# A change to a kernel

A Trainium2 kernel in raw Bass for eight cores. Each change is traced through the code before it is run; then its result is given, and at the end why.

## The inputs

From the reference program:

~~~python
kernel_name = 'mk_decoder_postln_d2_seqx_r8_97d042'
~~~

The reference program's inputs, by name, type and shape, before any split over the cores:

~~~text
x: float32 [32, 100, 256]
ctx_512: float32 [32, 1444, 64]
L0_attn_Wq: float32 [256, 256]
L0_attn_bq: float32 [256]
L0_attn_Wk: float32 [256, 256]
L0_attn_bk: float32 [256]
L0_attn_Wv: float32 [256, 256]
L0_attn_bv: float32 [256]
L0_attn_Wo: float32 [256, 256]
L0_attn_bo: float32 [256]
L0_xattn_Wq: float32 [256, 256]
L0_xattn_Wkv_expand: float32 [512, 64]
L0_xattn_Wout: float32 [256, 256]
L0_ffn_W1: float32 [1024, 256]
L0_ffn_W2: float32 [256, 1024]
L1_attn_w_norm: float32 [256]
L1_attn_w_qkv: float32 [384, 256]
L1_attn_w_out: float32 [256, 256]
L1_xattn_Wq: float32 [2048, 256]
L1_xattn_w_kc_q: float32 [16, 128, 192]
L1_xattn_w_kc_kv: float32 [16, 128, 64]
L1_xattn_W_qr: float32 [16, 192, 64]
L1_xattn_W_kr: float32 [16, 64, 64]
L1_xattn_Wo: float32 [256, 2048]
L1_ffn_w_gate: float32 [1024, 256]
L1_ffn_w_up: float32 [1024, 256]
L1_ffn_w_down: float32 [256, 1024]
~~~

## The kernel

This version passes the check below. Parts that the changes do not touch are left out, as marked.

~~~python
from contextlib import ExitStack
import numpy as np
import concourse.bass as bass
from concourse import mybir
F32 = mybir.dt.float32
F16 = mybir.dt.float16
BF16 = mybir.dt.bfloat16
ALU = mybir.AluOpType
ACT = mybir.ActivationFunctionType
AX = mybir.AxisListType
P = 128
CORES = 8
BY_BATCH = ("x", "ctx_512")
SLOTS = 4
HALF = SLOTS // 2
D = 256
DC = D // P
FF = 1024
FC = FF // P
LAT = 64
H0, HD0 = 16, 16
H1, KV1, HD1 = 32, 8, 8
HX, KX, QX, RX = 16, 128, 192, 64
QH = QX // 2
NKEY = 1444
NCH = 12
# ... lines 27 to 34 left out
HPB = 4
VROWS = P // HPB
SUM_ROW = HD0
NPIECE = 3
WSCALE = 64.0
UH = 4
UNITS = HX // UH
PAIRS = NCH // 2
CPIECE = NCH // NPIECE
# ... lines 44 to 56 left out
    return next(g for g, group in enumerate(GROUPS) if stage in group)
# ... lines 58 to 64 left out
        for stage in GROUPS[g]:
# ... lines 66 to 77 left out
def shape_constants(T):
# ... lines 79 to 92 left out
    cos1 = np.tile(np.concatenate([c, c], 1), (1, H1 + KV1)).astype(np.float32)
    sin1 = np.tile(np.concatenate([-s, s], 1), (1, H1 + KV1)).astype(np.float32)
# ... lines 95 to 102 left out
def decoder_kernel(nc, a):
    B, T, _ = a["x"].shape
    assert B == SLOTS and T <= P and HPB * T <= 512
    UQ = UH * T
    HU = UQ // 2
    with ExitStack() as ctx:
        def sb(name, shape, dt=F32):
            return ctx.enter_context(nc.sbuf_tensor(name, shape, dt))
        sems = {}
        def sem(name):
            if name not in sems:
                sems[name] = ctx.enter_context(nc.semaphore(name))
            return sems[name]
        ident = sb("ident_sb", [P, P])
        ident_b = sb("ident_b", [P, P], BF16)
        ident_h = sb("ident_h", [P, P], F16)
        ident_m = sb("ident_m", [P, P], F16)
        ones = sb("ones", [P, P])
        mhalf = sb("mhalf", [P, 1])
# ... lines 122 to 127 stand in the diff
        rows1 = sb("rows1_sb", [P, P // PART1])
        picks0 = sb("picks0_sb", [P, HPB, HD0 + 1])
        picks1 = sb("picks1_sb", [P, HPB, HD1 + 1])
        cos1 = sb("cos1_sb", [T, (H1 + KV1) * HD1])
        sin1 = sb("sin1_sb", [T, (H1 + KV1) * HD1])
# ... lines 133 to 135 left out
        w_a0 = {k: w_a0_all[:, n] for n, k in enumerate(("Wq", "Wk", "Wv", "Wo"))}
# ... lines 137 to 141 left out
        w_f0a = sb("f0_W1", [P, DC, FF])
        w_f0b = sb("f0_W2", [P, FC, D])
        w_norm = sb("w_norm_sb", [T, D])
        NQKV = (H1 + 2 * KV1) * HD1
        w_qkv_i = sb("w_qkv_i", [P, DC, NQKV], BF16)
        w_out_i = sb("w_out_i", [P, DC, D], BF16)
        w_f1g, w_f1d = w_f0a, w_f0b
        w_f1u = w_a0_all[:].rearrange("p n c e -> p (n c e)").rearrange("p (c f) -> p c f", c=DC)
# ... lines 150 to 169 left out
        score_room = sb("scores", [P, SLOTS, HPB * T])
        scores = [score_room[0:T, j].rearrange("t (h k) -> t h k", h=HPB) for j in range(SLOTS)]
# ... lines 172 to 187 left out
        w_f1s = [[parts_room[:, (2 * n + low) * DC:(2 * n + low + 1) * DC, :] for low in range(2)] for n in range(2)]
# ... lines 189 to 199 left out
        keyT_hi = [b.bitcast(F16)[:, 0:NKEY] for b in hid_room]
        q_hl = [sb(f"q_hl{i}", [P, UQ], F16) for i in range(2)]
        q_hm = [sb(f"q_hm{i}", [LAT + 1, UQ], F16) for i in range(2)]
        q_odd = [sb(f"q_odd{i}", [P, HU], F16) for i in range(2)]
        pmax = sb("pmax", [T, UH, NPIECE])
# ... lines 205 to 219 left out
        def part(rows, *shape):
# ... lines 221 to 223 left out
            views = [r[0:rows, at:at + n] for r in room]
# ... lines 225 to 228 left out
        wq_h, kckv_h, woT_h = [[w[:, lo:hi] for w in w128_h]
                               for lo, hi in ((0, D), (D, D + LAT), (D + LAT, D + LAT + D))]
# ... lines 231 to 243 left out
        def group_keys(j):
            return rot[j][:, H1 * HD1:].rearrange("t (g d) -> t g d", g=KV1).unsqueeze(2)\
                .broadcast_to([T, KV1, H1 // KV1, HD1])
# ... lines 247 to 250 left out
                    (w_out, a["L1_attn_w_out"].rearrange("(c p) e -> p c e", p=P))]
        x0_loads = [(w_x0kv, a["L0_xattn_Wkv_expand"]),
                    (w_x0q, a["L0_xattn_Wq"].rearrange("(c p) e -> p c e", p=P)),
                    (w_x0o, a["L0_xattn_Wout"].rearrange("(c p) e -> p c e", p=P))]
        f0_loads = [(w_f0a, a["L0_ffn_W1"].rearrange("(c p) e -> p c e", p=P)),
                    (w_f0b, a["L0_ffn_W2"].rearrange("(c p) e -> p c e", p=P))]
        rotary_loads = [(cosx, a["cosx"]), (sinx, a["sinx"]), (cos1, a["cos1"]), (sin1, a["sin1"]),
                        (w_norm, a["L1_attn_w_norm"].to_broadcast([T, D]))]
        late_loads = [(w_f1g[:], a["L1_ffn_w_gate"].rearrange("(c p) e -> p c e", p=P)),
                      (w_f1u, a["L1_ffn_w_up"].rearrange("(c p) e -> p c e", p=P)),
                      (w_f1d[:], a["L1_ffn_w_down"].rearrange("(c p) e -> p c e", p=P))]
        ROTATE_AT = [FRONT[FRONT.index(first) + n] for first in (("x0", H0 // HPB - 1, "turn"), ("a1", 0, "turn"))
                     for n in range(4)]
        ROTATE_STEPS = range(6, 30, 3)
        ROUND_AT = "hid_b"
        PREP_FROM = "ln3"
        PREP_TO = "out_a1"
        PREP_SLOTS = (1, 3)
        prep_points = [(stage, j) for stage, j in front_order() if j in PREP_SLOTS
# ... lines 270 to 275 stand in the diff
            eng.wait_ge(sem(name), j * R + r + 1)
        step_count = {"vector_step": 0, "pool_step": 0}
        def after_step(eng, name):
            step_count[name] += 1
            eng.wait_ge(sem(name), step_count[name])
        def need_round(eng, name, j, r, R):
            eng.wait_ge(half_sem(name, j), r * HALF + j % HALF + 1)
        FILL = {"x0_pause": 1, "oT1": 1, "ln3": 1, "normed": 2, "quant_x": 3, "quant_xT": 1, "qkv1": 1, "rope": 2, "low1": 3,
                "qT1": 1, "kT1": 1, "kT1_pause": 4, ("a1", 0, "scores"): 2, ("a1", 0, "turn"): 2, ("a1", 1, "scores"): 2,
                "quant_o": 3, "out_a1": 2}
        FILL_TURN, FILL_QUERY, FILL_MAX, FILL_ROW, FILL_CHUNK = 4, 4, 2, 4, 4
        EARLY_KEYS = {(("a1", 2 * n, "values"), SLOTS - 1): n for n in range(NPIECE)}
# ... lines 288 to 292 left out
        def need_nth(eng, name, j, tag, tags):
            if tags is XNORMS:
                eng.wait_ge(sem(name), norm_order.index((tag, j, 0)) + 1)
            else:
                eng.wait_ge(half_sem(name, j), tags.index(tag) * HALF + j % HALF + 1)
        def norm_sem(name, j):
            return sem(name) if name.startswith("xnorm") else half_sem(name, j)
        NU = SLOTS * UNITS
        NPAIR = NU * PAIRS
        SUM_OPS = PAIRS
        def added(g):
            U, p = divmod(g, PAIRS)
# ... lines 305 to 311 stand in the diff
        FFN = [("gate", 0), ("up", 0), ("gate", 1), ("up", 1)]
        def between(U, p):
# ... lines 314 to 320 stand in the diff
                uses.append([(FFN[p - 2][0], j - 1, FFN[p - 2][1])])
            if u == 2 and 0 < j < SLOTS - 1 and p == 1:
                uses.append([("down", j - 1, 0)])
            if u == UNITS - 2 and p in KEYS_AT and j < SLOTS - 1:
                uses.append([("keys", j + 1, KEYS_AT.index(p))])
            if p == 0 and u == UNITS - 2 and j + 1 < SLOTS:
                uses.append([("turn", j + 1, 0)])
            return uses
        def unit_items(g):
            U, p = divmod(g, PAIRS)
# ... lines 331 to 364 stand in the diff
            ends = [("front_end", j, 0) for j in range(SLOTS)]
            return ends[:1] + [("turn", 0, 0)] + late + [("query", 0, 0)] + ends[1:] \
                + maxima_of(0, 0, MAXIMA) + [("row", 0, 0), ("query", 1, 0)] \
                + [("chunk", 0, 0), ("chunk", 1, 0)]
        def tail():
# ... lines 370 to 374 left out
        ITEMS = opening() + [x for g in range(NPAIR) for x in unit_items(g)] + tail()
        norm_order = [item for item in ITEMS if item[0] in XNORMS]
        USES = ("keys", "query", "max", "row", "sums", "out", "flip", "gate", "up", "down", "turn")
        numbers = {x: n for n, x in enumerate(x for x in ITEMS if x[0] in USES and x[:2] != ("turn", 0))}
        BY_ACT = ("row",)
        act_count = {x: n + 1 for n, x in enumerate(x for x in numbers if x[0] in BY_ACT)}
        dve_count = {x: n + 1 for n, x in enumerate(x for x in numbers if x[0] not in BY_ACT)}
        def released(eng, item):
            if item in act_count:
                eng.wait_ge(sem("act_read"), act_count[item])
            else:
                eng.wait_ge(sem("dve_read"), dve_count[item])
        switch = ITEMS.index(("front_end", SLOTS - 1, 0))
        before, last_in, bank_of, first_use = {}, {}, {}, {}
        held = None
        FIRST_QUERY = ("query", 0, 0)
        before[FIRST_QUERY], first_use[FIRST_QUERY], bank_of[FIRST_QUERY] = [], [], SCORE[:1]
        for at, item in enumerate(ITEMS):
            if item == FIRST_QUERY:
                continue
            if item in numbers and item not in bank_of or item[0] == "out_begin":
# ... lines 396 to 409 left out
        def _(sp):
            sp.dma_start(xf_room[:], a["x"].rearrange("b t d -> t b d")).then_inc(sem("x_in"), 16)
            sp.dma_start(ctx_head[:], a["ctx_512"][:, 0:T, :].rearrange("b t d -> t b d")).then_inc(sem("x_in"), 16)
            sp.dma_start(ident[:], a["ident"]).then_inc(sem("x_in"), 16)
            def load(pairs, name):
                for dst, src in pairs:
                    sp.dma_start(dst[:], src).then_inc(sem(name), 16)
# ... lines 417 to 420 left out
            def load_head(h):
                i = h % 2
                if h >= 2:
                    sp.wait_ge(sem("head_weights_used"), h - 1)
                for dst, src in ((w128_h[i], a["head_w128"][h]), (w96_h[i], a["head_w96"][h]), (w64_h[i], a["head_w64"][h])):
                    sp.dma_start(dst, src).then_inc(sem(f"head_weights{i}"), 16)
# ... lines 427 to 430 left out
            sp.wait_ge(sem("tables_set"), 1)
            full = (KP - 1) * NCH
            for j in range(SLOTS):
                sp.dma_start(ctx_tok[j][0:KP - 1, :, :], a["ctx_512"][j, 0:full, :].rearrange("(p c) d -> p c d", c=NCH))\
                    .then_inc(sem("ctx_in"), 16)
                sp.dma_start(ctx_tok[j][KP - 1:KP, 0:LASTK, :], a["ctx_512"][j, full:NKEY, :]
                             .rearrange("(p c) d -> p c d", c=LASTK)).then_inc(sem("ctx_in"), 16)
            for h in range(2, HX):
                load_head(h)
            for j in (HALF - 1, SLOTS - 1):
                need(sp, "out_f0", j)
            for dst, src in late_loads:
                sp.dma_start(dst, src).then_inc(sem("late_weights"), 16)
            def repeat_keys(j):
                for k in range(NPIECE):
                    sp.wait_ge(sem("key_again"), j * NPIECE + k + 1)
                    lo, hi = chunk_at(k * CPIECE), chunk_at((k + 1) * CPIECE)
                    sp.dma_start(keyT_hi[j][LAT:P, lo:hi], keyT_hi[j][0:LAT, lo:hi]).then_inc(sem("key_twice"), 16)
            sp.wait_ge(sem("key_ones"), 1)
            for j in range(1, SLOTS):
                need_round(sp, "a1_scores", j, H1 // HPB - 1, H1 // HPB)
                sp.dma_start(keyT_lo[j][LAT:LAT + 1, :], keyT_lo[0][LAT:LAT + 1, :]).then_inc(sem("ones_again"), 16)
            repeat_keys(1)
            for j in range(SLOTS):
                if j + 2 < SLOTS:
                    repeat_keys(j + 2)
                need(sp, "final", j)
                sp.dma_start(a["out"][j], y[j][:]).then_inc(sem("stored"), 16)
            sp.wait_ge(sem("stored"), 16 * B)
        @block.tensor
        def _(pe):
            def mm(out, lhsT, rhs, start=True, stop=True):
                return nc.tensor.matmul(out, lhsT, rhs, start=start, stop=stop)
# ... lines 464 to 466 left out
            def fill(n):
                for _ in range(2 * n):
                    mm(psum[:, ACC, 0:2 * P], ident_b[:], filler)
# ... lines 470 to 513 left out
            def attention_round(j, stage):
                tag, r, half = stage
                heads, groups, hd, picks = (H0, H0, HD0, picks0) if tag == "x0" else (H1, KV1, HD1, picks1)
# ... lines 517 to 550 left out
            def front(j, stage):
# ... lines 552 to 565 left out
                elif stage == "kv_x0":
# ... lines 567 to 570 left out
                    mm(bank[0:T, DC * T:DC * T + D], ctx_headT[j][:], w_x0kv[:, D:2 * D]).then_inc(sem("kv_x0"), 1)
# ... lines 572 to 594 left out
                elif stage in ("hid_a", "hid_b"):
                    second = stage == "hid_b"
# ... lines 597 to 601 left out
                    feature_major(bank, w_f0a, xT[j], range(second * HPB, (second + 1) * HPB)).then_inc(half_sem("hid0", j), 1)
                elif stage == "out_f0":
                    need(pe, "gelu", j)
                    project(bank[0:T, 0:D], hid[j], w_f0b, FC).then_inc(sem("out_f0"), 1)
# ... lines 606 to 626 left out
            def project_heads(out, j, first, end):
                pe.wait_ge(sem("unit_out"), j * UNITS + end * UNITS // (HX // 2))
# ... lines 629 to 648 left out
            def score_chunk(n):
                U, c = divmod(n, NCH)
                j = U // UNITS
                if c == 0:
# ... lines 653 to 656 left out
                    pe.wait_ge(sem("q_again"), U + 1)
# ... lines 658 to 663 left out
                mm(out, keyT_lo[j][:, at:at + K], q_hm[U % 2][:], False, True).then_inc(sem("chunk_scores"), 1)
            def value_pair(g):
                U, p = divmod(g, PAIRS)
                pe.wait_ge(sem("chunk_exp"), (2 * g + 2))
                if p == 0 and U >= 1:
                    pe.wait_ge(sem("context_copied"), U)
# ... lines 670 to 676 left out
            def walk(items):
                for item in items:
# ... lines 679 to 690 left out
                    elif what == "out_begin":
# ... lines 692 to 706 left out
                    elif what == "query":
                        j, u = divmod(i, UNITS)
                        if u < 2 and j == 0:
                            need(pe, "xT4_sb", j)
                        elif u < 2:
                            released(pe, ("turn", j, 0))
                        for pair in range(UH // 2):
                            h = u * UH + 2 * pair
                            last = split_product(out[:, pair * T:(pair + 1) * T],
                                                 [[score_w[:, low, c, h:h + 2, :].rearrange("p h l -> p (h l)")
                                                   for c in range(DC)] for low in range(2)], xTx[j])
                        last.then_inc(sem("work_ready"), 1)
                        if i == 0:
                            fill(FILL_QUERY)
# ... lines 721 to 734 stand in the diff
                    elif what == "row":
                        pe.wait_ge(sem("umax"), (i + 1))
                        for h in range(UH):
                            last = mm(out[LAT:LAT + 1, h * T:(h + 1) * T], umax[:, h:h + 1], ident_m[0:T, 0:T])
                        last.then_inc(sem("work_ready"), 1)
                    elif what == "sums":
# ... lines 741 to 743 left out
                        else:
                            pe.wait_ge(sem("prob_sum"), i * SUM_OPS + PAIRS - 2)
                            pe.wait_ge(sem("chunk_exp"), 2 * NPAIR)
                            parts = [psums[:, 0], psums[:, 1], prob[(NPAIR - 1) % 4][:, 0], prob[(NPAIR - 1) % 4][:, 1]]
                        for n, part_of in enumerate(parts):
                            K = KP if n < 2 else chunk_keys(NCH - 1)
                            for half in range(2):
                                last = mm(out[half * LAT:(half + 1) * LAT, 0:HU], ones[0:K, 0:LAT],
                                          part_of[0:K, half * HU:(half + 1) * HU], n == 0, n == len(parts) - 1)
# ... lines 753 to 758 left out
                    elif what in ("gate", "up"):
                        released(pe, ("flip", i, 0))
                        pe.wait_ge(sem("w_split"), SPLITS)
                        for n in range(HPB):
                            m = k * HPB + n
                            last = split_product(out[:, n * T:(n + 1) * T],
                                                 [[w[:, c, m * P:(m + 1) * P] for c in range(DC)] for w in w_f1s[what == "up"]],
                                                 xTf)
                        last.then_inc(sem("work_ready"), 1)
                    elif what == "down":
                        pe.wait_ge(sem("late_weights"), 16 * len(late_loads))
# ... lines 770 to 775 left out
            for stage, j in front_order():
                if (stage, j) == (ROUND_AT, 0):
                    pe.wait_ge(sem("wabs"), 1)
                    mm(psum[:, 3, 0:2], ones[:], wstat[:, 0:2]).then_inc(sem("wabs_sum"), 1)
# ... lines 780 to 788 left out
        def _(act):
            def run(out, in_, func=ACT.Copy, **kw):
                return nc.scalar.activation(out, in_, func, **kw)
            def measure_weights():
                act.wait_ge(sem("a1_weights"), 16 * len(a1_loads))
                run(wtmp, w_qkv[:], ACT.Abs, accum_out=wstat[:, 0:1]).then_inc(sem("wabs_qkv"), 1)
                act.wait_ge(sem("wabs_qkv"), 1)
                run(wtmp[:, :, 0:D], w_out[:], ACT.Abs, accum_out=wstat[:, 1:2]).then_inc(sem("wabs"), 1)
            def prepare_head(n):
# ... lines 798 to 800 left out
                if third == 0:
                    act.wait_ge(sem("qrkr"), h + 1)
                    run(qrkr[i].rearrange("p c d -> p (c d)"), psum[0:QH, 1, 0:2 * LAT]).then_inc(sem("qrkr_sb"), 1)
                elif third == 1:
                    act.wait_ge(sem("cqk"), h + 1)
                    run(cqk[i], psum[:, 1, 2 * LAT:3 * LAT]).then_inc(sem("cqk_sb"), 1)
# ... lines 807 to 815 left out
            def front(j, stage):
                bank = front_bank[j]
                if isinstance(stage, tuple):
                    tag, r, half = stage
                    R, hd = (H0 // HPB, HD0) if tag == "x0" else (H1 // HPB, HD1)
                    if half == "values":
                        need_round(act, tag + "_values", j, r, R)
                        run(outT[j], bank[:, PVC:PVC + T]).then_inc(half_sem(tag + "_outT", j), 1)
                    elif half != "scores":
                        need_round(act, tag + "_turned", j, r, R + 1)
                        if half == "turn":
                            run(probsT[j][:], bank[0:T, 0:HPB * T].rearrange("p (h t) -> p h t", h=HPB), ACT.Exp,
                                scale=hd ** -0.5).then_inc(half_sem(tag + "_exp", j), 1)
# ... lines 829 to 833 left out
                elif stage in ("xT0", "xT1", "oT1", "xT2"):
# ... lines 835 to 837 left out
                    run(xT[j][:], two(bank)).then_inc(sem(stage + "_sb"), 1)
                elif stage == "qk0":
                    need(act, "qk0", j)
                    for n, bias in enumerate((0, 1)):
                        for c in range(DC):
                            z = bank[:, (n * DC + c) * T:(n * DC + c + 1) * T]
                            run(expq[j][:, n, c, :], z, ACT.Exp, bias=b_a0[:, bias, c:c + 1])
                            last = run(reluq[j][:, n, c, :], z, ACT.Relu, bias=b_a0[:, bias, c:c + 1])
                    last.then_inc(sem("exp_relu"), 1)
                elif stage == "kv_x0":
                    need(act, "kv_x0", j)
                    act.wait_ge(sem("tables_set"), 1)
                    run(kT0[j][:], two(bank)).then_inc(sem("kT0"), 1)
                    run(vaug[j][:, :, 0:HD0], bank[0:T, DC * T:DC * T + D].rearrange("p (h d) -> p h d", h=H0))\
                        .then_inc(sem("x0_v"), 1)
                elif stage == "q_x0":
                    need(act, "q_x0", j)
                    run(qT[j][:], two(bank)).then_inc(sem("x0_qT"), 1)
                elif stage == "hid_b":
                    if j % 2 == 1:
                        for i in (j - 1, j):
                            need(act, "grid", i)
                            run(hid[i][:], hid[i][:], ACT.Gelu_apprx_tanh).then_inc(sem("gelu"), 1)
                elif stage == "normed":
                    need(act, "ln3", j)
                    run(normed[j][:], xf[j][:], ACT.Square, accum_out=stat[j][:, 10:11]).then_inc(sem("squares"), 1)
                elif stage in ("quant_xT", "quant_oT"):
                    need(act, stage, j)
                    run(quantT[j][:], two(bank.bitcast(BF16))).then_inc(sem(stage + "_sb"), 1)
                elif stage == "rope":
                    need(act, "rotated", j)
                    q = rot[j][:, 0:H1 * HD1].rearrange("t (h d) -> t h d", d=HD1)
                    for s in (0, 2):
                        run(qparts[j][:, :, s, :], q)
                    for s in (0, 1):
                        last = run(kparts[j][:, :, s, :].rearrange("t (g r) d -> t g r d", g=KV1), group_keys(j))
                    last.then_inc(sem("high1"), 1)
                elif stage == "qT1":
# ... lines 876 to 881 stand in the diff
                    run(keyT_hi[j][0:LAT, lo:hi], w[0:LAT, 0:hi - lo]).then_inc(sem("key_again"), 1)
                    return
                run(keyT_hi[j][0:LAT, lo:hi], w[0:LAT, 0:hi - lo])
                run(keyT_hi[j][LAT:P, lo:hi], w[0:LAT, 0:hi - lo]).then_inc(sem("key_again"), 1)
            def early_keys(k):
# ... lines 887 to 889 left out
            def exp_chunk(n):
# ... lines 891 to 896 left out
                run(prob[g % 4][0:K, s, :], psum[0:K, SCORE[n % len(SCORE)], 0:UQ], ACT.Exp).then_inc(sem("chunk_exp"), 1)
            def walk(items):
                for item in items:
# ... lines 900 to 904 left out
                    elif what == "context":
                        act.wait_ge(sem("pairs_used"), (i + 1) * PAIRS)
                        u = i % UNITS
                        run(ctxn[u // 2][:, u % 2 * HU:(u % 2 + 1) * HU], psum[:, ACC, 0:HU]).then_inc(sem("context_copied"), 1)
                    elif what in ("ln5_end", "final_end"):
# ... lines 910 to 920 stand in the diff
                    elif what in ("turn", "keys", "query", "flip", "gate", "row"):
                        act.wait_ge(sem("work_ready"), numbers[item] + 1)
                        w = work_bank(item)
                        if what == "turn":
                            run(xTx[i][:, :, 0:T], two(w)).then_inc(sem("x_high"), 1)
                        elif what == "row":
                            run(q_hm[i % 2][LAT:LAT + 1, :], w[LAT:LAT + 1, 0:UQ]).then_inc(sem("act_read"), 1)
                        elif what == "keys":
                            copy_keys(i, k, w)
                        elif what == "query":
                            even, odd = w[0:LAT, 0:HU], w[LAT:P, 0:HU]
                            run(q_hl[i % 2][0:LAT, 0:HU], even, scale=1.0 / WSCALE)
                            run(q_odd[i % 2][LAT:P, :], odd, scale=1.0 / WSCALE)
                            run(q_hl[i % 2][0:LAT, HU:UQ], odd, scale=1.0 / WSCALE).then_inc(sem("q_high"), 1)
                        elif what == "flip":
                            run(xTf[:, :, 0:T], two(w)).then_inc(sem("f_high"), 1)
                        else:
                            run(fhid[:, k, :], w[:, 0:HPB * T], ACT.Tanh, scale=0.5 / WSCALE).then_inc(sem("tanh"), 1)
            for stage, j in front_order():
                if (stage, j) == (ROUND_AT, 0):
                    measure_weights()
                front(j, stage)
                if (stage, j) in PREPARE:
# ... lines 944 to 949 stand in the diff
            V = nc.vector
            dve.wait_ge(sem("x_in"), 48)
            dve.wait_ge(sem("tables"), 16 * len(table_loads))
            V.tensor_copy(ident_b[:], ident[:])
            V.tensor_copy(ident_h[:], ident[:])
            V.tensor_scalar(ident_m[:], ident[:], -1.0, None, ALU.mult)
            V.tensor_copy(mask[:], causal[:].unsqueeze(1).broadcast_to([T, HPB, T])).then_inc(sem("tables_made"), 1)
            def round_weights():
                dve.wait_ge(sem("wabs_sum"), 1)
                V.tensor_scalar(wstat[:, 2:3], psum[:, 3, 0:1], 1.0 / (D * NQKV), EPS, ALU.mult, ALU.max)
                V.tensor_scalar(wstat[:, 3:4], psum[:, 3, 1:2], 1.0 / (D * D), EPS, ALU.mult, ALU.max)\
# ... lines 961 to 963 left out
                V.tensor_scalar(wstat[:, 6:8], wstat[:, 2:4], 1.0 / 127.0, None, ALU.mult).then_inc(sem("wscale"), 1)
                dve.wait_ge(sem("wscale"), 3)
                dve.wait_ge(sem("wabs"), 1)
                for n, (w, wi, width) in enumerate(((w_qkv, w_qkv_i, NQKV), (w_out, w_out_i, D))):
                    t = wtmp[:, :, 0:width]
                    V.tensor_scalar(t, w[:], wstat[:, 4 + n:5 + n], MAGIC, ALU.mult, ALU.add).then_inc(sem("wround"), 1)
                    dve.wait_ge(sem("wround"), 3 * n + 1)
                    V.tensor_scalar(t, t, MAGIC, -1.0, ALU.subtract, ALU.max).then_inc(sem("wround"), 1)
# ... lines 972 to 974 left out
            def variance(j, tag, tags, name, t, st):
                V.bn_stats(st[:, 0:6], t[:]).then_inc(sem("vector_step"), 1)
                after_step(dve, "vector_step")
                V.bn_aggr(st[:, 6:8], st[:, 0:6]).then_inc(norm_sem(name + "_var", j), 1)
            def normalise(j, tag, tags, name, out, t, st):
                need_nth(dve, name + "_rstd", j, tag, tags)
                V.tensor_scalar(out[:], t[:], st[:, 6:7], st[:, 9:10], ALU.subtract, ALU.mult).then_inc(sem(tag), 1)
# ... lines 982 to 986 left out
            def attention_round(j, stage):
                tag, r, half = stage
                heads, hd = (H0, HD0) if tag == "x0" else (H1, HD1)
# ... lines 990 to 992 left out
                if half == "scores":
# ... lines 994 to 996 left out
                    V.tensor_tensor(scores[j][:], raw, rowmax[j][:].unsqueeze(2).broadcast_to([T, HPB, T]),
                                    ALU.subtract).then_inc(half_sem(tag + "_shifted", j), 1)
# ... lines 999 to 1008 left out
            def quantise(pair, src, col, tag):
# ... lines 1010 to 1019 left out
                V.tensor_scalar(both[:, :, 5:6], both[:, :, 4:5], 127.0, None, ALU.mult).then_inc(sem("vector_step"), 1)
# ... lines 1021 to 1025 left out
                for j in pair:
                    V.tensor_scalar(quant[j][:], src[j][:], MAGIC, 127.0, ALU.subtract, ALU.min).then_inc(sem(tag), 1)
            def front(j, stage):
# ... lines 1029 to 1035 left out
                elif stage == "v0":
                    need(dve, "v0", j)
                    need(dve, "phi", j)
                    for c in range(DC):
                        V.scalar_tensor_tensor(out=kv0[j][:, c, :], in0=bank[:, c * T:(c + 1) * T],
                                               scalar=b_a0[:, 2, c:c + 1], in1=reluq[j][:, 1, c, :],
                                               op0=ALU.add, op1=ALU.mult).then_inc(sem("phi_v"), 1)
# ... lines 1043 to 1059 left out
                elif stage in ("hid_a", "hid_b"):
                    half = int(stage == "hid_b")
# ... lines 1062 to 1085 left out
                elif stage == "rope":
                    need(dve, "rot_sin", j)
                    n = (H1 + KV1) * HD1
                    V.tensor_tensor(qkv[j][:, 0:n], qkv[j][:, 0:n], cos1[:], ALU.mult).then_inc(sem("vector_step"), 1)
# ... lines 1090 to 1098 left out
                elif stage == "kT1":
                    need(dve, "kT1", j)
                    V.tensor_copy(kpartsT[j][:], bank.bitcast(F16)[:, 0:H1 // HPB * T].rearrange("p (r t) -> p r t", t=T))\
                        .then_inc(sem("kT1_sb"), 1)
# ... lines 1103 to 1106 left out
                elif stage == "out_a1":
                    need(dve, "out_a1", j)
                    V.scalar_tensor_tensor(out=xf[j][:], in0=bank[0:T, 0:D], scalar=stat[j][:, 11:12],
                                           in1=xf[j][:], op0=ALU.mult, op1=ALU.add).then_inc(sem("vector_step"), 1)
                    after_step(dve, "vector_step")
                    variance(j, "ln4", NORMS, "norm", xf[j], stat[j])
            def prepare_head(n):
                h, third = divmod(n, 3)
                if third == 2:
                    dve.wait_ge(sem("head_high"), h + 1)
                    V.scalar_tensor_tensor(out=score_w[:, 1, :, h, :], scalar=WSCALE, in1=score_w[:, 0, :, h, :],
                                           in0=psum[:, 3, D:D + DC * LAT].rearrange("p (c d) -> p c d", c=DC),
                                           op0=ALU.mult, op1=ALU.subtract).then_inc(sem("head_stored"), 1)
# ... lines 1120 to 1124 left out
            def lower_keys(j, k, w):
                dve.wait_ge(sem("key_again"), j * NPIECE + k + 1)
                lo, hi = chunk_at(k * CPIECE), chunk_at((k + 1) * CPIECE)
                return V.tensor_tensor(keyT_lo[j][0:LAT, lo:hi], w[0:LAT, 0:hi - lo], keyT_hi[j][0:LAT, lo:hi],
                                       ALU.subtract)
            def walk(items):
                for item in items:
# ... lines 1132 to 1140 left out
                    elif what == "gate":
                        need(dve, "tanh", i, k, 2)
                        V.scalar_tensor_tensor(out=fhid[:, k, :], in0=fhid[:, k, :], scalar=1.0, in1=w[:, 0:HPB * T],
                                               op0=ALU.add, op1=ALU.mult).then_inc(sem("dve_read"), 1)
                    elif what == "up":
                        released(dve, ("gate", i, k))
                        V.scalar_tensor_tensor(out=fhid[:, k, :], in0=w[:, 0:HPB * T], scalar=0.5 / WSCALE ** 2, in1=fhid[:, k, :],
                                               op0=ALU.mult, op1=ALU.mult)\
                            .then_inc(sem("dve_read"), 1)
                    elif item == ("turn", 0, 0):
                        need(dve, "x_high", i)
                        lower(xTx[i], front_bank[0]).then_inc(sem("xT4_sb"), 1)
                    elif what == "turn":
                        need(dve, "x_high", i)
                        lower(xTx[i], w).then_inc(sem("dve_read"), 1)
# ... lines 1156 to 1166 stand in the diff
                    elif what == "keys":
                        lower_keys(i, k, w).then_inc(sem("dve_read"), 1)
                    elif what == "query":
                        dve.wait_ge(sem("q_high"), (i + 1))
                        for part, high, at in ((w[0:LAT, 0:HU], q_hl[i % 2][0:LAT, 0:HU], 0),
                                               (w[LAT:P, 0:HU], q_odd[i % 2][LAT:P, :], HU)):
                            low = V.scalar_tensor_tensor(out=q_hl[i % 2][LAT:P, at:at + HU], in0=part, scalar=1.0 / WSCALE,
                                                         in1=high, op0=ALU.mult, op1=ALU.subtract)
                        low.then_inc(sem("dve_read"), 1)
                        V.tensor_copy(q_hm[i % 2][0:LAT, :], q_hl[i % 2][0:LAT, :]).then_inc(sem("q_again"), 1)
                    elif what == "max":
# ... lines 1178 to 1184 stand in the diff
                            released(dve, item)
                            V.tensor_reduce(umax[:], pmax[:], AX.X, ALU.max).then_inc(sem("umax"), 1)
                    elif what == "sums":
                        if i >= 1:
                            dve.wait_ge(sem("unit_out"), i)
                        V.reciprocal(drec[:], w[:, 0:HU]).then_inc(sem("dve_read"), 1)
                        released(dve, item)
                        dve.wait_ge(sem("context_copied"), (i + 1))
                        u = i % UNITS
                        c = ctxn[u // 2][:, u % 2 * HU:(u % 2 + 1) * HU]
                        V.tensor_tensor(c, c, drec[:], ALU.mult).then_inc(sem("unit_out"), 1)
                    elif what == "out":
                        V.tensor_tensor(x[i][:], w[0:T, 0:D], x[i][:], ALU.add).then_inc(sem("dve_read"), 1)
                        released(dve, item)
# ... lines 1199 to 1213 left out
            walk(ITEMS)
        @block.gpsimd
        def _(pool):
            G = nc.gpsimd
            G.memset(ones[:], 1.0)
# ... lines 1219 to 1224 stand in the diff
                G.memset(qparts[j][:], 0.0)
                G.memset(kparts[j][:], 0.0)
            G.memset(ctx_room[:], 0.0).then_inc(sem("tables_set"), 1)
            pool.wait_ge(sem("tables"), 16 * len(table_loads))
            def root(j, tag, tags, name, st):
                need_nth(pool, name + "_var", j, tag, tags)
                G.tensor_tensor(st[:, 8:9], st[:, 7:8], eps[0:T, :], ALU.add).then_inc(sem("pool_step"), 1)
                after_step(pool, "pool_step")
                if tags is NORMS:
                    G.tensor_tensor(st[:, 9:10], st[:, 8:9], mhalf[0:T, :], ALU.pow).then_inc(norm_sem(name + "_rstd", j), 1)
                    return
                G.tensor_tensor(st[:, 9:10], st[:, 8:9], mhalf[0:T, :], ALU.pow).then_inc(sem("pool_step"), 1)
                after_step(pool, "pool_step")
                G.tensor_tensor(st[:, 10:11], st[:, 6:7], st[:, 9:10], ALU.mult).then_inc(sem("pool_step"), 1)
                after_step(pool, "pool_step")
                G.tensor_tensor(st[:, 11:12], st[:, 10:11], minus[0:T, :], ALU.mult).then_inc(norm_sem(name + "_rstd", j), 1)
            def block_keys(j, tag, r):
                heads, rows, blocks, keysT = (H0, rows0, kblock, kT0) if tag == "x0" else (H1, rows1, kblock1, kpartsT)
                per = rows.shape[1] // HPB
                if r >= 2:
                    need_round(pool, tag + "_scores", j, r - 2, heads // HPB)
                at = r % per * HPB
                G.tensor_tensor(blocks[j][:, r % 2, :, :],
                                keysT[j][:, r // per:r // per + 1, :].broadcast_to([P, HPB, T]),
                                rows[:, at:at + HPB].unsqueeze(2).broadcast_to([P, HPB, T]), ALU.mult)\
                    .then_inc(half_sem(tag + "_kblock", j), 1)
            def front(j, stage):
                if isinstance(stage, tuple):
                    tag, r, half = stage
                    if half == "scores" and r + 1 < (H0 if tag == "x0" else H1) // HPB:
# ... lines 1255 to 1258 left out
                elif stage in ("out_a0", "out_x0", "out_f0", "out_a1"):
                    tag = {"out_a0": "ln1", "out_x0": "ln2", "out_f0": "ln3", "out_a1": "ln4"}[stage]
                    root(j, tag, NORMS, "norm", stat[j])
                elif stage == "normed":
                    need(pool, "squares", j)
                    G.tensor_tensor(stat[j][:, 12:13], stat[j][:, 10:11], per_d[0:T, :], ALU.mult)\
                        .then_inc(sem("pool_step"), 1)
                    after_step(pool, "pool_step")
                    G.tensor_tensor(stat[j][:, 14:15], stat[j][:, 12:13], eps[0:T, :], ALU.add)\
                        .then_inc(sem("pool_step"), 1)
                    after_step(pool, "pool_step")
                    G.tensor_tensor(stat[j][:, 13:14], stat[j][:, 14:15], mhalf[0:T, :], ALU.pow)\
                        .then_inc(sem("rms"), 1)
                elif stage == "qkv1":
                    need(pool, "qkv1_sb", j)
                    n = (H1 + KV1) * HD1
# ... lines 1275 to 1277 left out
                    half = HD1 // 2
                    G.tensor_tensor(r3[:, :, 0:half], q3[:, :, half:HD1], s3[:, :, 0:half], ALU.mult)
                    G.tensor_tensor(r3[:, :, half:HD1], q3[:, :, 0:half], s3[:, :, half:HD1], ALU.mult)\
                        .then_inc(sem("rot_sin"), 1)
                    G.tensor_copy(vaug[j][:, 0:KV1, 0:HD1], qkv[j][:, n:].rearrange("t (g d) -> t g d", g=KV1))\
                        .then_inc(sem("a1_v"), 1)
# ... lines 1284 to 1289 stand in the diff
                if n == 0:
                    pool.wait_ge(sem("ctx_in"), 32 * SLOTS)
                    pool.wait_ge(sem("rotary"), 16 * len(rotary_loads))
                    if j > 0:
                        need(pool, "keys_rotated", j - 1)
                    G.tensor_tensor(keyrot[:, :, 0:half], ctx_tok[j][:, :, half:LAT], sx[:, :, 0:half], ALU.mult)
                elif n == 1:
                    G.tensor_tensor(keyrot[:, :, half:LAT], ctx_tok[j][:, :, 0:half], sx[:, :, half:LAT], ALU.mult)\
                        .then_inc(sem("keyrot"), 1)
                elif n == 2:
                    need(pool, "keyrot", j)
                    G.tensor_tensor(ctx_tok[j][:], ctx_tok[j][:], cosx[:].rearrange("p (c d) -> p c d", c=NCH),
                                    ALU.mult).then_inc(sem("key_cos"), 1)
                else:
                    need(pool, "key_cos", j)
                    G.tensor_tensor(key[j][:], ctx_tok[j][:], keyrot[:], ALU.add).then_inc(sem("keys_rotated"), 1)
            def add_probabilities(g):
                U, p = divmod(g, PAIRS)
                if p == 0 or g == NPAIR - 1:
                    return
                pool.wait_ge(sem("chunk_exp"), (2 * g + 2))
                if g > 1:
                    pool.wait_ge(sem("prob_sum"), (U * SUM_OPS + p - 1))
                K = chunk_keys(2 * p)
                old = prob[(g - 1) % 4] if p == 1 else psums
                G.tensor_tensor(psums[0:K, :, :], old[0:K, :, :], prob[g % 4][0:K, :, :], ALU.add)\
                    .then_inc(sem("prob_sum"), 1)
                if p == PAIRS - 1:
                    pool.wait_ge(sem("prob_sum"), (U * SUM_OPS + p))
                    if U >= 1:
                        pool.wait_ge(sem("work_ready"), numbers[("sums", U - 1, 0)] + 1)
                    G.tensor_tensor(ptotal[0:KP, :], psums[0:KP, 0, :], psums[0:KP, 1, :], ALU.add)\
                        .then_inc(sem("prob_sum"), 1)
            def walk(items):
                for item in items:
# ... lines 1325 to 1330 left out
                        add_probabilities(i)
                    elif what in ("ln5", "final"):
                        root(i, what, XNORMS, "xnorm", xstat[i])
            pieces = [(j, n) for j in range(SLOTS) for n in range(4)]
            for stage, slot in front_order():
# ... lines 1336 to 1341 stand in the diff
    from concourse.bass_utils import run_bass_kernel_spmd as _run
    v = {k: np.asarray(a) for k, a in inputs.items()}
    T = v["x"].shape[1]
    for k in ("L0_attn_Wq", "L0_attn_Wk", "L0_attn_Wv", "L0_attn_Wo", "L0_xattn_Wq", "L0_xattn_Wkv_expand",
              "L0_xattn_Wout", "L0_ffn_W1", "L0_ffn_W2", "L1_attn_w_qkv", "L1_attn_w_out", "L1_xattn_Wo",
              "L1_ffn_w_gate", "L1_ffn_w_up", "L1_ffn_w_down"):
# ... lines 1348 to 1362 left out
    for name, arr in v.items():
# ... lines 1364 to 1375 left out
~~~

## The check

Each version is built for the chip and then run in the instruction-level simulator with its race detector on. The run must end, and the outputs must be finite and agree with the reference within bounds. A version can fail by a data race, a semaphore race, a deadlock, NaN or inf, wrong values, a read of memory that it has not written, or a refusal by the build. The simulator fills memory that was never written with NaN and refuses most reads of bytes that still belong to an earlier tile.

## Change 1, to the kernel above

~~~diff
--- before.py
+++ after.py
@@ -122,6 +122,7 @@
         eps = sb("eps", [P, 1])
         per_d = sb("per_d", [P, 1])
         minus = sb("minus", [P, 1])
+        scale = sb("scale", [P, 1])
         causal = sb("causal_sb", [T, T])
         mask = sb("mask", [T, HPB, T], BF16)
         rows0 = sb("rows0_sb", [P, P // HD0])
@@ -270,6 +271,13 @@
                        and FRONT.index(PREP_FROM) <= FRONT.index(stage) < FRONT.index(PREP_TO)]
         PREPARE = {prep_points[n * len(prep_points) // (3 * HX)]: n for n in range(3 * HX)}
         assert len(PREPARE) == 3 * HX
+        SPLITS = 2 * DC * 2
+        SPLIT_IN = {(("a1", r, "scores"), SLOTS - 1): r for r in range(H1 // HPB)}
+        assert len(SPLIT_IN) == SPLITS
+        def split_piece(n):
+            which, c, half = n // (2 * DC), n // 2 % DC, n % 2
+            lo, hi = half * FF // 2, (half + 1) * FF // 2
+            return [w_f1s[which][low][:, c, lo:hi] for low in range(2)] + [(w_f1g, w_f1u)[which][:, c, lo:hi]]
         def half_sem(name, j):
             return sem(f"{name}_{'ab'[j // HALF]}")
         def need(eng, name, j, r=0, R=1):
@@ -305,7 +313,8 @@
             return U * SUM_OPS + max(p, 1)
         EARLY_HEADS = HX // 2 // UNITS * (UNITS - 1)
         MAXIMA = UH // 2 * NPIECE
-        MAX_AT = (0, 1, 3, 4, MAXIMA, MAXIMA, MAXIMA)
+        MAX_GROUP = 2
+        MAX_AT = (0, 2, 4, 4, MAXIMA, MAXIMA, MAXIMA)
         def maxima_of(U, lo, hi):
             return [("max", U, k) for k in range(lo, hi)]
         KEYS_AT = (0, 2, 4)
@@ -314,7 +323,7 @@
             uses = []
             j, u = divmod(U, UNITS)
             if U + 1 < NU:
-                uses += [maxima_of(U + 1, k, k + 1) for k in range(MAX_AT[p], MAX_AT[p + 1])]
+                uses += [maxima_of(U + 1, k, k + MAX_GROUP) for k in range(MAX_AT[p], MAX_AT[p + 1], MAX_GROUP)]
             if u == 1 and j > 0 and p == 1:
                 uses.append([("flip", j - 1, 0)])
             if u == 1 and 0 < j < SLOTS - 1 and 1 < p <= 1 + len(FFN):
@@ -331,34 +340,31 @@
             j, u = divmod(U, UNITS)
             uses = between(U, p)
             chunks = [("chunk", n, 0) for n in (2 * g + 2, 2 * g + 3) if n < NU * NCH]
-            late = [("out_begin", j, 0)] if g == NPAIR - 2 else []
-            if g in SPLIT_AT:
-                late.append(("split", SPLIT_AT.index(g), 0))
+            late = [("out_begin", j, 0)] if g == NPAIR - 1 else []
             if g in ROTATE_STEPS:
                 late.append(("rotate", 0, HALF * 4 + ROTATE_STEPS.index(g)))
             everything = [use for group in uses for use in group]
             pairs = [("pair", g - 1, 0), ("pair", g, 0)] if p % 2 else []
             if p < PAIRS - 1:
-                first, second, rest = uses[0] if uses else [], uses[1] if len(uses) > 1 else [], \
-                    [use for group in uses[2:] for use in group]
-                items = first + chunks + second if p == 0 else chunks[:1] + first + chunks[1:] + second + pairs
+                first, rest = uses[0] if uses else [], [use for group in uses[1:] for use in group]
+                if p == 0:
+                    items = first + chunks
+                elif p == 1:
+                    items = chunks + pairs + first
+                else:
+                    items = chunks + first + pairs
                 items += [("sums", U - 1, 0)] if p == 3 and U >= 1 else []
                 items += rest
                 items += [("query", U + 2, 0)] if p == PAIRS - 2 and U + 2 < NU else []
                 items += late
             else:
                 items = [("row", U + 1, 0)] if U + 1 < NU else []
+                items += pairs
                 items += [("out", j - 1, 0)] if u == 0 and j > 0 else []
-                items += pairs + chunks[:1] + [("context", U, 0)] + chunks[1:] + everything + late
+                items += chunks[:1] + [("context", U, 0)] + chunks[1:] + everything + late
             if j > 0 and (u, p) in NORM_AT and (j < SLOTS - 1 or NORM_AT[u, p].startswith("ln5")):
                 items.append((NORM_AT[u, p], j - 1, 0))
             return items
-        SPLITS = 2 * DC * 2
-        SPLIT_AT = [u * PAIRS + p for u in range(UNITS) for p in (PAIRS - 2, PAIRS - 1)]
-        def split_piece(n):
-            which, c, half = n // (2 * DC), n // 2 % DC, n % 2
-            lo, hi = half * FF // 2, (half + 1) * FF // 2
-            return [w_f1s[which][low][:, c, lo:hi] for low in range(2)] + [(w_f1g, w_f1u)[which][:, c, lo:hi]]
         NORM_AT = {(0, 5): "ln5", (1, 0): "ln5_end", (2, 2): "final", (2, 4): "final_end"}
         def opening():
             late = [("front", j, stage) for stage in LATE for j in range(HALF, SLOTS)]
@@ -721,14 +727,14 @@
                     elif what == "max":
                         j = i // UNITS
                         if k == 0:
-                            released(pe, ("query", i, 0))
+                            pe.wait_ge(sem("q_high"), i + 1)
                             if i % UNITS == 0 and j > 0:
                                 pe.wait_ge(sem("key_twice"), 16 * NPIECE * j)
                         heads, piece = k // NPIECE, k % NPIECE
                         lo, hi = chunk_at(piece * CPIECE), chunk_at((piece + 1) * CPIECE)
-                        for s in range(2):
-                            h = 2 * heads + s
-                            last = mm(out[0:T, s, 0:hi - lo], q_hl[i % 2][:, h * T:(h + 1) * T], keyT_hi[j][:, lo:hi])
+                        for s, q in enumerate((q_hl, q_odd)):
+                            rows = slice(s * LAT, (s + 1) * LAT)
+                            last = mm(out[0:T, s, 0:hi - lo], q[i % 2][rows, heads * T:(heads + 1) * T], keyT_hi[j][rows, lo:hi])
                         last.then_inc(sem("work_ready"), 1)
                         if i == 0:
                             fill(FILL_MAX)
@@ -876,6 +882,11 @@
                     need(act, "qT1", j)
                     run(qpartsT[j][:], bank.bitcast(F16)[:, 0:H1 // HPB * T].rearrange("p (r t) -> p r t", t=T))\
                         .then_inc(sem("qT1_sb"), 1)
+            def split_high(n):
+                high, low, w = split_piece(n)
+                need(act, "kT1_sb", SLOTS - 1)
+                act.wait_ge(sem("late_weights"), 16 * len(late_loads))
+                run(high, w, scale=WSCALE).then_inc(sem("w_high"), 1)
             def copy_keys(j, k, w):
                 lo, hi = chunk_at(k * CPIECE), chunk_at((k + 1) * CPIECE)
                 if j > 0:
@@ -910,11 +921,6 @@
                         tag, t = ("ln5", x[i]) if what == "ln5_end" else ("final", y[i])
                         need_nth(act, "xnorm_rstd", i, tag, XNORMS)
                         run(y[i][:], t[:], ACT.Identity, scale=xstat[i][:, 9:10], bias=xstat[i][:, 11:12]).then_inc(sem(tag), 1)
-                    elif what == "split":
-                        high, low, w = split_piece(i)
-                        need(act, "kT1_sb", SLOTS - 1)
-                        act.wait_ge(sem("late_weights"), 16 * len(late_loads))
-                        run(high, w, scale=WSCALE).then_inc(sem("w_high"), 1)
                     elif item == ("turn", 0, 0):
                         act.wait_ge(sem("xT4"), 1)
                         run(xTx[0][:, :, 0:T], two(front_bank[0])).then_inc(sem("x_high"), 1)
@@ -944,6 +950,8 @@
                     prepare_head(PREPARE[stage, j])
                 if (stage, j) in EARLY_KEYS:
                     early_keys(EARLY_KEYS[stage, j])
+                if (stage, j) in SPLIT_IN:
+                    split_high(SPLIT_IN[stage, j])
             walk(ITEMS)
         @block.vector
         def _(dve):
@@ -1156,11 +1164,6 @@
                     elif what == "flip":
                         need(dve, "f_high", i)
                         lower(xTf[:], w).then_inc(sem("dve_read"), 1)
-                    elif what == "split":
-                        dve.wait_ge(sem("w_high"), i + 1)
-                        high, low, w = split_piece(i)
-                        V.scalar_tensor_tensor(out=low, in0=w, scalar=WSCALE, in1=high, op0=ALU.mult, op1=ALU.subtract)\
-                            .then_inc(sem("w_split"), 1)
                     elif what == "down":
                         V.tensor_tensor(y[i][:], w[0:T, 0:D], y[i][:], ALU.add).then_inc(sem("dve_read"), 1)
                         released(dve, item)
@@ -1178,7 +1181,7 @@
                         heads, piece = k // NPIECE, k % NPIECE
                         if k == 0 and i > 0:
                             dve.wait_ge(sem("umax"), i)
-                        V.tensor_reduce(pmax[:, 2 * heads:2 * heads + 2, piece:piece + 1],
+                        V.tensor_reduce(pmax[:, heads:UH:UH // 2, piece:piece + 1],
                                         w[0:T, :, 0:chunk_at((piece + 1) * CPIECE) - chunk_at(piece * CPIECE)],
                                         AX.X, ALU.max).then_inc(sem("dve_read"), 1)
                         if k == MAXIMA - 1:
@@ -1219,6 +1222,7 @@
             G.memset(mhalf[:], -0.5)
             G.memset(eps[:], EPS)
             G.memset(minus[:], -1.0)
+            G.memset(scale[:], WSCALE)
             G.memset(per_d[:], 1.0 / D).then_inc(sem("constants_set"), 1)
             for j in range(SLOTS):
                 G.memset(vaug[j][:], 1.0)
@@ -1284,6 +1288,12 @@
                 elif stage == "kT1":
                     need(pool, "kT1_sb", j)
                     block_keys(j, "a1", 0)
+            def split_low(n):
+                high, low, w = split_piece(n)
+                need(pool, "w_high", n)
+                G.tensor_tensor(w, w, scale[:].broadcast_to([P, FF // 2]), ALU.mult).then_inc(sem("w_scaled"), 1)
+                need(pool, "w_scaled", n)
+                G.tensor_tensor(low, w, high, ALU.subtract).then_inc(sem("w_split"), 1)
             def rotate_keys(j, n):
                 half = LAT // 2
                 sx = sinx[:].rearrange("p (c d) -> p c d", c=NCH)
@@ -1336,6 +1346,8 @@
                 front(slot, stage)
                 if slot == HALF - 1 and stage in ROTATE_AT:
                     rotate_keys(*pieces[ROTATE_AT.index(stage)])
+                if (stage, slot) in SPLIT_IN:
+                    split_low(SPLIT_IN[stage, slot])
             walk(ITEMS)
 def kernel(**inputs):
     import concourse.bacc as _bacc
~~~

### Trace

1. The hunks, in order:
- `scale`: a new [P, 1] F32 SBUF tile.
- `SPLITS`, `split_piece`: moved up; `SPLIT_IN`: new. `SPLIT_IN` ties eight splits to `("a1", r, "scores")` of slot 3. `SPLIT_AT` goes.
- `MAX_GROUP = 2` and `MAX_AT`: maxima are emitted in twos.
- `unit_items`: new order of chunks, pairs and maxima; `out_begin` at `NPAIR - 1` instead of `NPAIR - 2`; no split items.
- PE "max": waits `q_high`; uses `q_hl` rows 0:64 and `q_odd` rows 64:128 against `keyT_hi`.
- ACT: `split_high`, called in the front loop; its walk branch removed.
- DVE: split branch removed; the `pmax` slice becomes strided.
- Pool: memset of `scale`, and `split_low` in the front loop with the new semaphore `w_scaled`.

2. `scale`. It costs a few bytes per partition. `G.memset(scale[:], WSCALE)` precedes the `ctx_room` memset that raises `tables_set`. SP issues the `ctx_in` loads after `tables_set`, and the pool waits `ctx_in` in the first `rotate_keys`, at an x0 stage of slot 1. That lies before any a1 stage of slot 3, so the value is written before `split_low` reads it.

3. `SPLIT_IN` count. H1 // HPB = 32 // 4 = 8 keys, and SPLITS = 2 * 2 * 2 = 8, so the assert holds. `split_piece(0)` gives which 0, c 0, columns 0:512; `split_piece(5)` gives which 1, c 0, columns 512:1024; `split_piece(7)` gives which 1, c 1, columns 512:1024. All eight pieces are covered once.

4. Max operands. The "query" branch of ACT puts even heads (0, 2) in `q_hl[0:LAT, 0:HU]` and odd heads (1, 3) in `q_odd[LAT:P, :]` and in `q_hl[0:LAT, HU:UQ]`, so the column order is 0, 2, 1, 3. For heads = 0 the new code takes column block 0 of each, that is positions 0 and 2. `pmax[:, heads:UH:UH // 2]` with heads = 0 names positions 0 and 2, and with heads = 1 positions 1 and 3. These match. `q_high` is raised on the last of the three ACT writes, and ACT is a strict FIFO, so both operands exist. The low part of q is dropped from the maximum. The same maximum goes through `umax` into the row of `q_hm` for all keys, so it only shifts the exponent. The two matmuls use different row tiles but differ in the index `s` of `out`; the definition of that bank view is left out.

5. Does the new write into `w_f1s` hit live data? It lies in `parts_room`, whose definition is left out. `need(act, "kT1_sb", SLOTS - 1)` waits for 4 and is kept from the old branch. What else shares that room cannot be closed from the printed lines.

6. `split_low`. `need(pool, "w_high", n)` waits n + 1, and `w_scaled` likewise waits n + 1, raised by the multiply just before it. The last trip, n = 7, waits for 8. PE's "gate" waits `w_split` >= 8. The counts agree. All operands are in SBUF, so GpSimd may use them.

7. `split_high` at its new place. It waits `act.wait_ge(sem("late_weights"), 16 * len(late_loads))`, that is 48. Can those loads be issued before ACT gets past this point? SP issues them after

`for h in range(2, HX): load_head(h)`

and each such call begins with `sp.wait_ge(sem("head_weights_used"), h - 1)`. For h = 15 the wait is for 14. The buffer is `h % 2`, so h - 1 means that heads 0 to h - 2 are used, one count per head. The late loads therefore need head 13 to have been used.

8. When is head 13 prepared? `PREPARE` maps `prep_points[n * len(prep_points) // 48]` to n, with n = 3h + third (`divmod(n, 3)`). Head 13 starts at n = 39, at index 39L/48 = 0.8125 L. The points are those of slots 1 and 3 from `ln3` up to, not including, `out_a1`.

9. Where is `("a1", 0, "scores")` of slot 3 among those points? `FRONT` itself is left out, but its printed names give, per slot, about ten stages (`ln3`, `normed`, `quant_x`, `quant_xT`, `qkv1`, `rope`, `low1`, `qT1`, `kT1`, `kT1_pause`), then eight rounds of scores, turn and values (24 stages), then `quant_o` and `quant_oT`. That is about 36 per slot and L about 72, so n = 39 falls at index 58. Even if slot 1 runs entirely ahead, slot 3's first scores stage is at about 36 + 10 = 46, and at least 25 slot-3 points follow or include it. For that stage to lie beyond 0.8125 L, about 25 remaining points would have to be under 0.1875 L, so L would have to exceed about 130. The named stages do not give that many. At index 46 only n up to about 30, near head 10, has been placed.

10. Can PE use head 13 without ACT? ACT's loop runs `front`, then `prepare_head`, then `early_keys`, then `split_high`. It stops in `split_high(0)`, and everything later on ACT is behind that wait. The later `prepare_head` calls raise `qrkr_sb` and `cqk_sb`, and the later `front` calls raise `a1_exp` for slot 3, `run(probsT[j][:], ...)` under `half == "turn"`. The PE lines that wait on these are left out. But PE's value product needs `probsT`, which only ACT writes, and the preparation of each head needs `qrkr`, also copied out of PSUM by ACT. PE therefore cannot reach n = 39 on its stream, which lies several a1 rounds later.

11. The cycle: ACT waits `late_weights` 48; SP, in order, waits `head_weights_used` at a head of about 12 or later and so never issues `late_loads`; PE waits for ACT's copies. The pool also stops in `need(pool, "w_high", 0)`. Before the change the split was a walk item, after the whole front loop and so after all 48 preparations, which is why the same wait was harmless there. No hunk moves the late loads ahead of `load_head`.

12. The rest. `unit_items`: at p = 1 the pairs precede the maxima, and at p = 5 they precede the chunks; pair g waits `chunk_exp` 2g + 2, for chunks emitted one step earlier, so this closes. `out_begin` moves one step later, and its bank handling is left out.

13. Weighing. The cycle in steps 7 to 11 is met in the front, before any unit is walked, and holds on every schedule, because SP and ACT each take their own stream in order. The aliasing in step 5 and the banks in step 4 are only open points. The remaining doubt is the left-out stage list and the left-out raise of `head_weights_used`. The forecast is that ACT, SP, PE and the pool wait on one another for ever in slot 3's first a1 round.

Verdict before the run: it deadlocks (chance of passing: 7 in 100).

### Result

The version deadlocked.

~~~text
DeadlockException: Deadlock detected!
simulate(): machine quiescent with 41 timeline(s) still parked — deadlock:
  core 0 I-111: parked on SemWait { wait: SyncWait { sync_type: semaphore, id: 111, ant_name: Some("head_weights_used"), wait_mode: sem_ge_imm, wait_value: Some(6), wait_reg: None }, receive_overhead_ns: 0 }
  core 0 I-1189: parked on SemWait { wait: SyncWait { sync_type: semaphore, id: 188, ant_name: Some("a1_exp_a"), wait_mode: sem_ge_imm, wait_value: Some(3), wait_reg: None }, receive_overhead_ns: 12 }
  core 0 I-4750: parked on SemWait { wait: SyncWait { sync_type: semaphore, id: 113, ant_name: Some("late_weights"), wait_mode: sem_ge_imm, wait_value: Some(48), wait_reg: None }, receive_overhead_ns: 8 }
[cut]
~~~

## Trying a fix

Steps 7 to 11 found this cycle. ACT holds the `late_weights` wait for 48; SP holds `head_weights_used` for 6, which is `load_head(7)`, so `late_loads` are unissued. The `a1_exp_a` wait for 3 is slot 0's round 1, likely PE's. Having passed 5, SP can issue them after head 6.

~~~diff
--- before.py
+++ after.py
@@ -444,8 +444,9 @@
             for h in range(2, HX):
                 load_head(h)
-            for j in (HALF - 1, SLOTS - 1):
-                need(sp, "out_f0", j)
-            for dst, src in late_loads:
-                sp.dma_start(dst, src).then_inc(sem("late_weights"), 16)
+                if h == 6:
+                    for j in (HALF - 1, SLOTS - 1):
+                        need(sp, "out_f0", j)
+                    for dst, src in late_loads:
+                        sp.dma_start(dst, src).then_inc(sem("late_weights"), 16)
             def repeat_keys(j):
                 for k in range(NPIECE):
~~~

SP reached head 7 while ACT was parked, and slot 3 was by then past `out_f0`, so both moved waits can be met and the three loads bring 48. Earlier issue keeps the `out_f0` guards on the reused weights. The risk is a left-out view sharing `w_a0_all` or `parts_room`, or a bank fault in the new item order that the deadlock hid. Neither shows in the printed lines, so a pass is more likely than not. Chance of passing: 77 in 100.

The patched version passed the check.

The pass confirms that issuing `late_loads` after head 6 breaks the cycle, with the change kept whole; the patched version was not run on a chip. It cures the fault. Heads 7 to 15 now queue behind the `out_f0` waits. `h == 5` should do by the same reasoning; it was not run. Leaving only the `w_f1d` load behind the loop would not do by itself, although `split_piece` never uses `w_f1d`: `split_high` waits for 48, and the two other loads bring only 32. The waiter on `a1_exp_a` was a guess at left-out lines.

## Why change 1 failed

The deciding rule comes from the code: each engine takes its own waits in order. Before the change the wait for the late weights stood in ACT's walk, after the front loop, so ACT had served every head before it could be held there. A chip would hang too, because the Trainium skill's DMA page puts a DMA's semaphore waits on the issuing sequencer; that was not run.

The trace in hindsight. The forecast was right, with the right cause. Step 7 found the wait behind the head loop, and steps 10 and 11 closed the cycle. Step 11 is false in "at a head of about 12 or later": SP stood at h = 7. Step 9's "near head 10" came from letting slot 1 run entirely ahead; five heads had been counted, and slot 0's round 1 was still awaited, so the slots interleave. Step 9 rested on the left-out `FRONT`, step 10 on left-out PE waits. The patched version keeps the `w_f1s` writes of step 5 and the maxima of step 4, so those doubts close for the simulator only.

To carry over. When a wait on a load moves earlier in an engine's stream, check every wait that the issuing queue must pass before that load, and whether any of them needs work standing behind the moved wait.
